# A change to a kernel

A Trainium2 kernel in raw Bass. Each change is traced through the code before it is run; then its result is given, and at the end why.

## The inputs

From the reference program:

~~~python
kernel_name = 'mk_cond_seq_d2_seqx_r8_5b48ae'
~~~

The reference program's inputs, by name, type and shape:

~~~text
x: float32 [32, 128, 128]
cond_1024: float32 [32, 128]
mask_BxSxSx11_ik0: int32 [32, 128, 128, 11]
L0_cond_W_mod: float32 [128, 768]
L0_cond_b_mod: float32 [768]
L0_cond_W_qkv: float32 [128, 3072]
L0_cond_W_out: float32 [1024, 128]
L0_cond_b_out: float32 [128]
L0_cond_W1: float32 [128, 512]
L0_cond_b1: float32 [512]
L0_cond_W2: float32 [512, 128]
L0_cond_b2: float32 [128]
L1_cond_W_self: float32 [128, 256]
L1_cond_b_self: float32 [128]
L1_cond_w_bias: float32 [11]
L1_cond_b_bias: float32 []
L1_cond_Wq: float32 [2, 128, 128]
L1_cond_bq: float32 [2, 128]
L1_cond_Wk: float32 [2, 128, 128]
L1_cond_bk: float32 [2, 128]
L1_cond_Wout: float32 [2, 16, 8, 128]
L1_cond_bout: float32 [2, 128]
~~~

## The kernel

This version passes the check below. Parts that the changes do not touch are left out, as marked.

~~~python
import numpy as np
import concourse.bass as bass
from concourse import mybir
from contextlib import ExitStack
B, T, D = 32, 128, 128
PAIRS = B // 2
HEADS, DH = 16, 64
INNER = HEADS * DH
CHUNKS = INNER // 128
MLP = 512
MCH = MLP // 128
EPS = 1e-5
QSCALE = DH ** -0.5
NG = 20
L = 11
GH, GD = 16, 8
# ... lines 17 to 19 left out
BM = 2 * NG
# ... lines 21 to 29 left out
class Programs:
    def __init__(self, sync=None, gpsimd=None, tensor=None, scalar=None, vector=None, **parts):
        self.sync, self.gpsimd, self.tensor, self.scalar, self.vector = sync, gpsimd, tensor, scalar, vector
        self.parts = parts
class Step:
    def __init__(self, half, par):
        self.half, self.par, self.n = half, par, half * 2 + par
def zero_wait(eng, s, value):
    if not isinstance(value, int) or value > 0:
        eng.wait_ge(s, value)
KEPT = 12
def setup_phase(nc, g, a, ctx):
    def sb(name, shape, dt=F32):
        return ctx.enter_context(nc.sbuf_tensor(name, shape, dt))
    def sem(name):
        return ctx.enter_context(nc.semaphore(name))
# ... lines 46 to 54 left out
    rows = sb("rows_sb", [B, 128])
# ... lines 56 to 108 left out
    def gpsimd(pool):
        pool.memset(g.ident[:], 0.0).then_inc(ident_steps, 1)
        pool.wait_ge(ident_steps, 1)
        pool.affine_select(out=g.ident[:], in_=g.ident[:], compare_op=ALU.not_equal, fill=1.0, base=0,
                           pattern=[[-1, 128]], channel_multiplier=1).then_inc(ident_steps, 1)
# ... lines 114 to 116 left out
    def store_rows(pool):
        pool.wait_ge(g.row_steps, 1)
        pool.dma_start(g.rows_d, rows[:]).then_inc(rows_stored, 16)
# ... lines 120 to 132 left out
    def cast_w1(act):
        act.wait_ge(w1_loaded, 16)
        act.activation(g.w1_hi[:], w1_raw[:], ACT.Copy).then_inc(hi_ready, 1)
    def make_silu(dve):
# ... lines 137 to 141 left out
        dve.tensor_tensor(siluT[:], siluT[:], cT[:], ALU.mult).then_inc(silu_steps, 1)
# ... lines 143 to 155 left out
    def save_rows(dve):
# ... lines 157 to 159 left out
        dve.tensor_scalar(g.modT[:, :, 7], g.modT[:, :, 6], b_outT[:], None, ALU.mult).then_inc(g.gate_cols_made, 1)
        dve.wait_ge(rows_ready, 1)
        dve.tensor_copy(rows[:], row_ps).then_inc(g.row_steps, 1)
    def split(dve, k):
# ... lines 164 to 166 left out
        dve.scalar_tensor_tensor(out=g.wq_lo[:, cols], in0=w_raw[:, cols],
                                 scalar=QSCALE if n < 2 else 1.0,
                                 in1=g.wq_hi[:, cols].bitcast(F32),
                                 op0=ALU.mult, op1=ALU.subtract).then_inc(g.part_split[k], 1)
# ... lines 171 to 189 left out
    def wait_high(pe, steps):
        pe.wait_ge(hi_ready, steps)
    def wait_columns(pe, count):
        pe.wait_ge(cols_saved, count)
    return Programs(sync=sync, gpsimd=gpsimd, tensor=tensor, scalar=scalar, store_rows=store_rows, wait_rows=wait_rows,
# ... lines 195 to 200 left out
def edge_phase(nc, g, ctx):
    def sem(name):
        return ctx.enter_context(nc.semaphore(name))
# ... lines 204 to 216 left out
    MAIN = 16
# ... lines 218 to 220 left out
        at = bass.ds(i * TS, TS) if not isinstance(i, int) else slice(i * TS, i * TS + TS)
        return g.sums[:, which].rearrange("p (j t) -> p j t", j=CELLS // TS)[:, :, at]
    def load(sp, i):
        toks = bass.ds(i * TS, TS) if not isinstance(i, int) else slice(i * TS, i * TS + TS)
        sp.dma_start(raw[:, 0:BM, :].rearrange("p r l -> p (r l)"),
                     adj_p[i][:, :, 0:NG, :].rearrange("b t m l -> t b (m l)")).then_inc(cells_loaded, 16)
        for c in range(ROWCH):
            dst = raw[:, BM + c * TS:BM + c * TS + TS, :].rearrange("p t l -> p (t l)")
            rows = g.adj[8 * c:8 * c + 8, 0:MAIN, toks, :] if c < 4 else g.adj[:, MAIN:NG, toks, :]
            sp.dma_start(dst, rows.rearrange("b m t l -> b m (t l)")).then_inc(cells_loaded, 16)
    def cast(act, i):
        act.wait_ge(cells_loaded, i * (16 * LOADS) + 16 * LOADS)
        zero_wait(act, labels_summed, i)
        act.activation(val, raw, ACT.Copy).then_inc(cells_cast, 1)
# ... lines 235 to 237 left out
    def weigh(pool, i):
        pool.wait_ge(cells_summed, i + 1)
        pool.tensor_tensor(val, val, g.w_bias[:].unsqueeze(1).broadcast_to([128, CELLS, L]),
                           ALU.mult).then_inc(cells_weighted, 1)
# ... lines 242 to 252 left out
    def make_bias(dve):
        first = slice(0, PAIRS * BM)
        dve.tensor_scalar(off, g.sums[:, 0, first], 0.0, NEG, ALU.is_le, ALU.mult).then_inc(off_made, 1)
# ... lines 256 to 268 left out
        for src, at in from_rows(g.bank[0]):
# ... lines 270 to 273 left out
        for src, at in from_rows(g.bank[1]):
# ... lines 275 to 278 left out
    return Programs(load=load, wait_raw_free=wait_raw_free, cast=cast, sum_cells=sum_cells, weigh=weigh, sum_labels=sum_labels,
                    turn_sums=turn_sums, make_bias=make_bias,
                    make_turned_bias=make_turned_bias)
def attention_phase(nc, g, ctx, setup, ffn, graph, edges):
    def sb(name, shape, dt=F32):
        return ctx.enter_context(nc.sbuf_tensor(name, shape, dt))
    def sem(name):
        return ctx.enter_context(nc.semaphore(name))
# ... lines 287 to 335 left out
        return tuple(use for use in BODY if use[0] not in absent)
# ... lines 337 to 339 left out
        bank = bank_of(s, name)
# ... lines 341 to 343 left out
        before = sum(1 for n in range(-1, s.n) for use in uses(n) if counted(use))
# ... lines 345 to 372 left out
    def wait_empty(eng, s, name):
        mine = 0 if name in ("xt0", "xt", "fed") else 1
        zero_wait(eng, bank_free[bank_of(s, name)], count_to(s, name, True) - mine)
# ... lines 376 to 386 left out
        at = bass.ds(s.n * 2, 2) if not isinstance(s.n, int) else slice(2 * s.n, 2 * s.n + 2)
# ... lines 388 to 403 left out
    def sync(sp):
        def body(s):
# ... lines 406 to 408 left out
            if at(s, PAIRS - 2):
                sp.wait_ge(x1_stored, (PAIRS - 3) * 16)
# ... lines 411 to 416 stand in the diff
                load_residual(sp, s)
            if more(s, 1):
# ... lines 419 to 437 left out
    def gpsimd(pool):
# ... lines 439 to 443 left out
        def normalise(s, half, b):
            pool.wait_ge(rsum_ready, unit_of(s, half, b) + 1)
            p = p_of(half, b)
            for grp in range(2):
                heads = slice(4 * grp, 4 * grp + 4)
                pool.tensor_tensor(p[:, heads, :], p[:, heads, :],
                                   p_rsum[:, b, heads].unsqueeze(2).broadcast_to([128, 4, T]),
                                   ALU.mult).then_inc(p_ready, 1)
        def body(s):
# ... lines 453 to 459 left out
            if at(s, PAIRS - 2):
                fed = ffn.parts["pool_steps"](pool)
                fed.set_constants()
# ... lines 463 to 466 left out
        setup.gpsimd(pool)
        pool.memset(ln_const[:, 0], EPS).then_inc(ln_const_set, 1)
# ... lines 469 to 475 stand in the diff
        def last_body():
            fed = ffn.parts["pool_steps"](pool)
# ... lines 478 to 487 left out
    def tensor(pe):
# ... lines 489 to 495 left out
        def project_qk(s, name, parts=(None, None)):
# ... lines 497 to 524 left out
        def scores(s, half, b):
# ... lines 526 to 528 left out
            zero_wait(pe, exp_done, unit_of(s, half, b) * 8 - 8)
            for j in range(4):
                for e in range(2):
                    rows = slice(64 * e, 64 * e + 64)
# ... lines 533 to 690 left out
        half, b = int(name[1]), "ab".index(name[2])
        return v[:, b, half * 512:half * 512 + 512]
    def scalar(act):
        def save(s, name):
            wait_full(act, s, name)
            bank = bank_of(s, name)
            act.activation(qk_dst(name) if name[0] == "q" else v_dst(name), work_ps[bank],
                           ACT.Copy).then_inc(bank_free[bank], 1)
        def save_turned(s, half, b):
# ... lines 700 to 702 left out
            act.activation(pT[b][:, 4:8, :].rearrange("p m t -> p (m t)"), work_ps[bank],
                           ACT.Copy).then_inc(bank_free[bank], 1)
        def exps(s, half, b, first, count):
# ... lines 706 to 708 left out
            for m in range(first, first + count):
                j, e = m // 2, m % 2
                act.activation(p[:, m, :], s_ps[b][:, e, j, :], ACT.Exp,
                               bias=neg_max[:, b, 4 * e + j:4 * e + j + 1],
                               accum_out=p_sum[:, b, m:m + 1]).then_inc(exp_done, 1)
        def body(s):
# ... lines 715 to 731 left out
            if at(s, 0):
                act.wait_ge(g.kept_loaded, KEPT * 16)
                act.activation(g.w_out_hi[:], g.w_out_raw, ACT.Copy).then_inc(w_out_high, 1)
# ... lines 735 to 749 left out
        def last_body():
# ... lines 751 to 767 left out
            for b in range(2):
                at_step, name = weighted_at(LAST, 1, b)
                wait_full(act, at_step, name)
                act.activation(oT_hi[:, 4:8, b, :],
                               work_ps[bank_of(at_step, name)].rearrange("p (c t) -> p c t", c=4),
                               ACT.Copy).then_inc(oT_high, 1)
# ... lines 774 to 789 left out
    def vector(dve):
# ... lines 791 to 799 left out
        def ln_apply(s):
            dve.wait_ge(ln_rstd_made, s.n + 1)
            for b in range(2):
                dve.tensor_scalar(xhat[:, b, :], x_in[:, b, :], meanvar[:, b, 0:1], rstd[:, b:b + 1],
                                  ALU.subtract, ALU.mult).then_inc(xhat_ready, 1)
# ... lines 805 to 868 left out
        def save_v(s, name):
            wait_full(dve, s, name)
            bank = bank_of(s, name)
            dve.tensor_copy(v_dst(name), work_ps[bank]).then_inc(bank_free[bank], 1)
        def body(s):
            prev, nxt, second = step_from(s, -1), step_from(s, 1), step_from(s, 2)
# ... lines 875 to 886 left out
            if more(s, 2):
                ln_moments(second)
                wait_moments(second)
# ... lines 890 to 966 left out
        part = setup.parts
# ... lines 968 to 977 left out
        part["wait_first_columns"](dve)
# ... lines 979 to 1003 left out
    return Programs(sync=sync, gpsimd=gpsimd, tensor=tensor, scalar=scalar, vector=vector,
                    store_last_x1=store_last_x1)
def step_from(s, k):
    return Step(s.half + (s.par + k) // 2, (s.par + k) % 2)
def more(s, k):
    return not isinstance(s.n, int) or 0 <= s.n + k < PAIRS
def at(s, n):
    return isinstance(s.n, int) and s.n == n
def ffn_phase(nc, g, ctx, graph, edges):
    def sb(name, shape, dt=F32):
        return ctx.enter_context(nc.sbuf_tensor(name, shape, dt))
    def sem(name):
        return ctx.enter_context(nc.semaphore(name))
    def sems(name):
        return [sem(f"{name}{n}") for n in range(2)]
# ... lines 1019 to 1038 left out
    out_ps = [g.bank[3][:, 512 * n:512 * n + 2 * T] for n in range(2)]
    x_loaded, res_loaded = sems("f_x_loaded"), sems("f_res_loaded")
# ... lines 1041 to 1054 left out
    out_full = sem("f_out_full")
# ... lines 1056 to 1068 left out
    pair = lambda n: Step(n // 2, n % 2)
    def turn_ps(s):
        return second_turn_ps if at(s, 1) else next_turn_ps
    def sync(sp, store_last_x1=None, steps=False):
# ... lines 1073 to 1089 left out
        run_bodies(sp, body, start=1)
    def gpsimd(pool, steps=False):
# ... lines 1092 to 1101 left out
        def set_constants():
# ... lines 1103 to 1122 left out
        begin = graph.parts["pool_steps"](pool)
# ... lines 1124 to 1130 left out
    def tensor(pe, steps=False):
        def turn(s, dst):
            pe.wait_ge(xhat_ready, s.n * 2 + 2)
            zero_wait(pe, modulated, s.n)
# ... lines 1135 to 1148 left out
        def output(s):
            pe.wait_ge(gelu_done, s.n * 4 + 4)
            zero_wait(pe, gated, s.n - 1)
# ... lines 1152 to 1154 left out
            last.then_inc(out_full, 1)
        def turn_back(s):
            pe.wait_ge(gated, s.n + 1)
            zero_wait(pe, x2_ready, s.n)
            for b in range(2):
                last = pe.transpose(back_ps[:, b * D:b * D + D], gatedT[:, b, :], g.ident[:])
# ... lines 1161 to 1168 left out
        if steps:
# ... lines 1170 to 1174 left out
        begin = graph.parts["tensor_steps"](pe)
# ... lines 1176 to 1183 left out
        edges.parts["turn_sums"](pe, 0)
        pe.wait_ge(gelu_done, PAIRS * 4)
        edges.parts["turn_sums"](pe, 1)
# ... lines 1187 to 1197 stand in the diff
        begin.turn_self(pair(1))
        begin.turn_x(pair(2))
        turn_back(pair(PAIRS - 1))
# ... lines 1201 to 1206 stand in the diff
        act.activation(table_seen[:], g.b1T[:, 0:1], func).then_inc(inc, 1)
    def scalar(act, steps=False):
        def gelu(s, first):
            act.wait_ge(hid_full, s.n * 2 + (first // 2 + 1))
            for c in range(first, first + 2):
                act.activation(hT[:, s.par, c, :], hid_ps[s.par][:, c, :], ACT.Gelu,
                               bias=g.b1T[:, c:c + 1]).then_inc(gelu_done, 1)
        def modulate(s):
            act.wait_ge(mod_cols_ready, s.n + 1)
            act.wait_ge(turned, s.n + 1)
            zero_wait(act, xT_split, s.n * 2)
            for b in range(2):
                last = act.activation(xT[:, b, :], turn_ps(s)[:, b * T:b * T + T], ACT.Identity,
                                      scale=mod_cols[:, s.par, b, 3:4], bias=mod_cols[:, s.par, b, 2:3])
            last.then_inc(modulated, 1)
        def gate(s):
            act.wait_ge(gate_cols_ready, s.n + 1)
            act.wait_ge(out_full, s.n + 1)
            zero_wait(act, turned_back, s.n)
            for b in range(2):
                last = act.activation(gatedT[:, b, :], out_ps[s.par][:, b * T:b * T + T], ACT.Identity,
                                      scale=gate_cols[:, s.par, b, 4:5], bias=gate_cols[:, s.par, b, 5:6])
            last.then_inc(gated, 1)
        def body(s):
# ... lines 1231 to 1234 left out
            if at(s, PAIRS - 2):
                begin.save_xT(pair(0))
            gate(step_from(s, -1))
        if steps:
# ... lines 1239 to 1241 left out
        begin = graph.parts["scalar_steps"](act)
        run_bodies(act, body, stop=PAIRS - 1)
        gelu(pair(PAIRS - 1), 0)
        gelu(pair(PAIRS - 1), 2)
        begin.save_selfT(pair(0))
# ... lines 1247 to 1253 stand in the diff
        gate(pair(PAIRS - 1))
        begin.save_selfT(pair(1))
        begin.weights(pair(0), 0)
# ... lines 1257 to 1263 stand in the diff
            for b in range(2):
                dve.bn_stats(stats[:, b, :], x_in[:, s.par, b, :]).then_inc(stats_made, 1)
# ... lines 1266 to 1269 left out
        def normalise(s):
            dve.wait_ge(rstd_made, s.n + 1)
            for b in range(2):
                dve.tensor_scalar(xhat[:, b, :], x_in[:, s.par, b, :], meanvar[:, b, 0:1], rstd[:, b:b + 1],
                                  ALU.subtract, ALU.mult).then_inc(xhat_ready, 1)
# ... lines 1275 to 1277 left out
        def split(s):
            flat = xT[:].rearrange("p b t -> p (b t)")
            dve.wait_ge(modulated, s.n + 1)
            zero_wait(dve, hid_full, s.n * 2)
# ... lines 1282 to 1284 left out
        def residual(s):
            flat = lambda t: t[:, s.par].rearrange("p b f -> p (b f)")
            dve.wait_ge(res_loaded[s.par], s.half * 16 + 16)
            zero_wait(dve, x2_stored[s.par], s.half * 16)
# ... lines 1289 to 1333 left out
        begin = graph.parts["vector_steps"](dve)
# ... lines 1335 to 1352 left out
    return Programs(sync=sync, gpsimd=gpsimd, tensor=tensor, scalar=scalar, vector=vector,
                    sync_steps=lambda sp: sync(sp, steps=True), pool_steps=lambda pool: gpsimd(pool, True),
# ... lines 1355 to 1357 left out
def graph_phase(nc, g, ctx, edges):
    def sb(name, shape, dt=F32):
        return ctx.enter_context(nc.sbuf_tensor(name, shape, dt))
    def sem(name):
        return ctx.enter_context(nc.semaphore(name))
    def sems(name):
        return [sem(f"{name}{n}") for n in range(2)]
    HC = 128 // NG
    KC = HC * NG
# ... lines 1367 to 1372 stand in the diff
    q_row = sb("g_q_row", [128, 2, 2, D])
    self_nat = sb("g_self", [128, 2, 2, D])
    self_b = sb("g_self_b", [128, 2, 2, D])
    b_gsum = sb("g_b_sum", [128, D])
    xT = sb("g_xT", [128, 2 * T])
    selfT = sb("g_selfT", [128, 2, T])
# ... lines 1379 to 1389 stand in the diff
    r_sum = sb("g_r_sum", [128, 2, 2, GH])
    o = g.late_outputs[:].rearrange("p (s b d f) -> p s b d f", s=2, b=2, d=2)
    o_sum = sb("g_o_sum", [128, 2, D])
    y = sb("g_y", [128, 2, 2, D])
    aff_ps = [g.bank[n][:].rearrange("p (s c) -> p s c", s=2)[:, :, 0:HM]
              .rearrange("p s (d h m) -> p s d h m", d=2, h=GH // 2) for n in range(2)]
    wT_ps = [g.bank[3][:, 0:GCH * T], g.bank[2][:, 512:512 + GCH * T]]
    first_k_ps, next_k_ps = g.bank[2][:, 768:768 + 2 * BM], g.bank[3][:, GCH * T:GCH * T + 2 * BM]
# ... lines 1398 to 1407 stand in the diff
    q_full, q_saved = sem("g_q_full"), sem("g_q_saved")
    k_full, k_saved = sem("g_k_full"), sem("g_k_saved")
    v_full, v_saved = sem("g_v_full"), sem("g_v_saved")
# ... lines 1411 to 1415 left out
    shifted = sem("g_shifted")
    exp_done = sem("g_exp_done")
    wT_full = sems("g_wT_full")
    wT_saved = sems("g_wT_saved")
    out_full = sem("g_out_full")
    r_sum_ready = sem("g_r_sum_ready")
    o_ready = sem("g_o_ready")
    o_added = sem("g_o_added")
    y_ready = sem("g_y_ready")
    last_steps = sem("g_last_steps")
# ... lines 1426 to 1432 stand in the diff
        with eng.Fori(2, PAIRS // 2 - 2) as r:
            body(Step(r, 0))
            body(Step(r, 1))
        for n in range(PAIRS - 4, PAIRS + 1):
# ... lines 1437 to 1475 stand in the diff
                         g.rows_p[s.n].partition_broadcast(128)).then_inc(q_row_loaded[s.par], 16)
        def load_res(s):
# ... lines 1478 to 1486 left out
        def body(s):
# ... lines 1488 to 1490 left out
                load(step_from(s, 4))
            if more(s, -1):
# ... lines 1493 to 1498 stand in the diff
        for n in range(2):
            load_res(Step(0, n))
# ... lines 1501 to 1509 left out
    def gpsimd(pool, steps=False):
        def block_keys(s, b):
            if b == 0:
                pool.wait_ge(k_saved, s.n + 1)
            pool.tensor_tensor(k_block[:, s.par, b], g.blockmask[:].rearrange("p (h m) -> p h m", h=HALF).unsqueeze(1)
                               .broadcast_to([128, 2, HALF, NG]),
                               kT[:, :, b, :].unsqueeze(2).broadcast_to([128, 2, HALF, NG]),
                               ALU.mult).then_inc(k_block_ready, 1)
        def sum_outputs(s):
            pool.wait_ge(o_ready, unit_count(s, 1))
            zero_wait(pool, y_ready, s.n)
# ... lines 1521 to 1524 left out
        def finish(s):
            pool.wait_ge(rectified, s.n + 1)
            pool.wait_ge(res_loaded[s.par], s.half * 16 + 16)
            zero_wait(pool, y_stored[s.par], s.half * 16)
            pool.tensor_tensor(y[:, s.par], o_sum[:], x_res[:, s.par], ALU.add).then_inc(y_ready, 1)
        def add_output_bias(s):
            zero_wait(pool, o_added, s.n * 2 - 2)
            pool.wait_ge(self_saved, s.n + 1)
            pool.tensor_tensor(self_b[:, s.par], self_nat[:, s.par],
                               b_gsum[:].unsqueeze(1).broadcast_to([128, 2, D]), ALU.add).then_inc(self_b_ready, 1)
# ... lines 1535 to 1550 left out
    def tensor(pe, steps=False):
        def turn_x(s):
            pe.wait_ge(x_loaded[s.par], s.half * 16 + 16)
            zero_wait(pe, selfT_saved, s.n)
            if at(s, 1):
                pe.wait_ge(q_saved, 1)
            for b in range(2):
                last = pe.transpose(turns_ps[:, b * T:b * T + T], x_in[:, s.par, b, :], g.ident[:])
            last.then_inc(xT_full, 1)
        def self_features(s):
            pe.wait_ge(xT_saved, s.n + 1)
            zero_wait(pe, q_saved, s.n)
            for b in range(2):
                last = pe.matmul(turns_ps[:, b * D:b * D + D], xT[:, b * T:b * T + T], g.w_self[:, 0, :],
                                 start=True, stop=True)
            last.then_inc(self_full, 1)
        def turn_self(s):
            pe.wait_ge(self_saved, s.n + 1)
            for b in range(2):
                last = pe.transpose(turns_ps[:, b * T:b * T + T], self_nat[:, s.par, b, :], g.ident[:])
            last.then_inc(selfT_full, 1)
        def keys(s):
            pe.wait_ge(selfT_saved, s.n + 1)
            zero_wait(pe, wT_saved[0], unit_count(step_from(s, -2), 1))
            for d in range(2):
                last = pe.matmul(k_ps(s)[:, d * BM:d * BM + BM], g.gqk_w[:, 2 + d, :],
                                 selfT[:, :, 0:NG], start=True, stop=True)
            last.then_inc(k_full, 1)
        def queries(s):
            if more(s, 1) and not at(s, 0):
                pe.wait_ge(xT_saved, s.n + 2)
            for d in range(2):
# ... lines 1583 to 1597 stand in the diff
                pe.wait_ge(q_saved, s.n + 1)
            pe.wait_ge(k_block_ready, unit_count(s, b))
            zero_wait(pe, shifted, unit_count(s, b) - 2)
            for d in range(2):
                for half in range(2):
                    rows = slice(64 * half, 64 * half + 64)
                    last = pe.matmul(aff_ps[b][:, half, d].rearrange("p h m -> p (h m)"), qT[rows, d, b, :],
                                     k_block[rows, s.par, b, d].rearrange("p h m -> p (h m)"), start=True, stop=True)
            last.then_inc(aff_full, 1)
        def turn_w(s, b):
            pe.wait_ge(exp_done, unit_count(s, b))
            if b == 0 and more(s, 1):
                pe.wait_ge(k_saved, s.n + 2)
            for d in range(2):
                zero_wait(pe, wT_saved[d], unit_count(s, b) - 1)
                flat = w[:, b, d].rearrange("p h m -> p (h m)")
                for c in range(GCH):
                    rows = min(KC, HM - c * KC)
                    last = pe.transpose(wT_ps[d][0:rows, c * T:c * T + T], flat[:, c * KC:c * KC + rows],
# ... lines 1617 to 1651 stand in the diff
                weights_v(s, 0)
            if second:
                turn_self(step_from(s, 2))
            if here:
                turn_w(s, 1)
            if at(s, PAIRS - 1):
# ... lines 1658 to 1665 stand in the diff
                keys(step_from(s, 2))
                queries(step_from(s, 2))
            if here:
                weights_v(s, 1)
# ... lines 1670 to 1677 stand in the diff
        def save_xT(s):
            act.wait_ge(xT_full, s.n + 1)
# ... lines 1680 to 1693 stand in the diff
                last = act.activation(qT[:, d].rearrange("p b t -> p (b t)"), turns_ps[:, d * 2 * T:d * 2 * T + 2 * T],
                                      ACT.Identity, bias=q_bias[:, d:d + 1], scale=GSCALE)
            last.then_inc(q_saved, 1)
        def save_k(s):
            zero_wait(act, k_block_ready, s.n * 2)
            act.wait_ge(k_full, s.n + 1)
            for d in range(2):
                last = act.activation(kT[:, d].rearrange("p b m -> p (b m)"), k_ps(s)[:, d * BM:d * BM + BM],
                                      ACT.Identity, bias=g.gqk_b[:, 2 + d:3 + d])
# ... lines 1703 to 1706 left out
        def weights(s, b):
            act.wait_ge(shifted, unit_count(s, b))
            flat = w[:, b].rearrange("p d h m -> p (d h m)")
            act.activation(flat, flat, ACT.Exp).then_inc(exp_done, 1)
        def save_wT(s, b):
            for d in range(2):
                act.wait_ge(wT_full[d], unit_count(s, b))
                full_rows = HM // KC
                act.activation(wT[:, d, 0:full_rows, :].rearrange("p c t -> p (c t)"),
                               wT_ps[d][0:KC, 0:full_rows * T], ACT.Copy)
                rest = HM - full_rows * KC
                act.activation(wT[0:rest, d, full_rows, :], wT_ps[d][0:rest, full_rows * T:GCH * T],
                               ACT.Copy).then_inc(wT_saved[d], 1)
        def body(s):
            here, nxt, second = more(s, 0), more(s, 1), more(s, 2)
            if here:
# ... lines 1723 to 1726 left out
            if second:
                save_selfT(step_from(s, 2))
            if here:
                save_wT(s, 1)
            if more(s, 3):
                save_xT(step_from(s, 3))
# ... lines 1733 to 1744 stand in the diff
        run_bodies(act, body)
    def vector(dve, steps=False):
# ... lines 1747 to 1749 left out
        def save_self(s):
            dve.wait_ge(g.rows_tested, s.n + 1)
            dve.wait_ge(q_row_loaded[s.par], s.half * 16 + 16)
            zero_wait(dve, self_b_ready, s.n - 1)
            dve.wait_ge(self_full, s.n + 1)
            for b in range(2):
                last = dve.scalar_tensor_tensor(out=self_nat[:, s.par, b, :], in0=q_row[:, s.par, b, :],
# ... lines 1757 to 1766 stand in the diff
                last = dve.tensor_tensor(aff_ps[b][:, half], aff_ps[b][:, half],
                                         g.sums[:, :, bias_at(s, b)].unsqueeze(2)
                                         .broadcast_to([128, 2, HALF, NG]), ALU.add)
# ... lines 1770 to 1772 left out
        def row_max(s, b):
            dve.wait_ge(biased, unit_count(s, b))
            dve.reduce_max(by_head(w_max[:, b]), by_half(aff_ps[b]), AX.X).then_inc(max_ready, 1)
        def shift_scores(s, b):
            dve.wait_ge(max_ready, unit_count(s, b))
            dve.tensor_tensor(w[:, b].rearrange("p d (s h) m -> p s d (h m)", s=2),
                              aff_ps[b].rearrange("p s d h m -> p s d (h m)"),
                              w_max[:, b].unsqueeze(2).broadcast_to([128, 2 * GH, NG]),
                              ALU.subtract).then_inc(shifted, 1)
        def invert_sums(s, b):
            dve.wait_ge(out_full, unit_count(s, b))
            dve.reciprocal(r_sum[:, b], out_ps[:, :, :, GD]).then_inc(r_sum_ready, 1)
        def save_out(s, b):
            dve.wait_ge(r_sum_ready, unit_count(s, b))
            dve.tensor_tensor(o[:, s.par, b].rearrange("p d (h v) -> p d h v", h=GH), out_ps[:, :, :, 0:GD],
                              r_sum[:, b].unsqueeze(3).broadcast_to([128, 2, GH, GD]),
                              ALU.mult).then_inc(o_ready, 1)
        def finish_last(s, b):
            out = y[:, s.par, b]
            dve.wait_ge(o_ready, unit_count(s, b))
# ... lines 1793 to 1802 left out
        def body(s):
            here, nxt, second = more(s, 0), more(s, 1), more(s, 2)
            if here:
# ... lines 1806 to 1808 left out
                invert_sums(step_from(s, -1), 1)
                save_out(step_from(s, -1), 1)
# ... lines 1811 to 1820 stand in the diff
                invert_sums(s, 0)
                save_out(s, 0)
            if at(s, PAIRS - 1):
                finish_last(s, 0)
# ... lines 1825 to 1832 stand in the diff
            begin = Kept()
            begin.save_self, begin.add_bias, begin.row_max = save_self, add_bias, row_max
# ... lines 1835 to 1842 stand in the diff
    with ExitStack() as ctx:
        def sb(name, shape, dt=F32):
            return ctx.enter_context(nc.sbuf_tensor(name, shape, dt))
        g = Kept()
        g.rows_d = nc.dram_tensor("rows_scratch", (B, D), F32, kind="Internal").ap()
        x1_d = nc.dram_tensor("x1_scratch", (B, T, D), F32, kind="Internal").ap()
        x2_d = nc.dram_tensor("x2_scratch", (B, T, D), F32, kind="Internal").ap()
# ... lines 1850 to 1858 left out
        g.w_out_hi = sb("w_out_hi", [128, CHUNKS, D], F32R)
        g.w_out_lo = sb("w_out_lo", [128, CHUNKS, D], F32R)
        g.gate_cols_made = ctx.enter_context(nc.semaphore("gate_cols_made"))
        g.late_blocks = sb("late_blocks", [128, 2 * 2 * 2 * GH * NG])
        g.late_weights = sb("late_weights", [128, 2 * 2 * GH * NG])
        g.late_outputs = sb("late_outputs", [128, 2 * 2 * 2 * GH * GD])
# ... lines 1865 to 1868 left out
        g.w2 = sb("w2_sb", [128, MCH, D])
        g.w_self = sb("w_self_sb", [128, 2, D])
        g.b_selfT = sb("b_selfT_sb", [128, 1])
        g.nonzero = sb("nonzero_rows", [128, B])
        g.rows_summed = ctx.enter_context(nc.semaphore("rows_summed"))
        g.rows_tested = ctx.enter_context(nc.semaphore("rows_tested"))
# ... lines 1875 to 1881 stand in the diff
        g.blockmask = sb("blockmask", [128, GH // 2 * NG])
        g.kept_loaded = ctx.enter_context(nc.semaphore("kept_loaded"))
# ... lines 1884 to 1889 left out
        g.sums = sb("edge_sums", [128, 2, PAIRS * BM + ROWCH * T])
        g.edges_made = ctx.enter_context(nc.semaphore("edges_made"))
        g.wide = sb("wide", [128, CHUNKS * 2 * 2 * T])
        g.bank = [ctx.enter_context(nc.psum_tensor(f"banks{n}", [128, 1024], F32)) for n in range(4)]
        setup = setup_phase(nc, g, a, ctx)
        edges = edge_phase(nc, g, ctx)
        graph = graph_phase(nc, g, ctx, edges)
        ffn = ffn_phase(nc, g, ctx, graph, edges)
        attention = attention_phase(nc, g, ctx, setup, ffn, graph, edges)
        with nc.Block() as block:
            @block.sync
            def _(sp):
                attention.sync(sp)
                ffn.sync(sp, attention.parts["store_last_x1"])
                graph.sync(sp)
# ... lines 1905 to 1915 left out
            def _(act):
                attention.scalar(act)
                ffn.scalar(act)
                graph.scalar(act)
            @block.vector
            def _(dve):
                attention.vector(dve)
                ffn.vector(dve)
                graph.vector(dve)
def kernel(**inputs):
    import numpy as _np
# ... lines 1927 to 1930 left out
    t = {k: _np.asarray(v) for k, v in inputs.items()}
    gqk = _np.stack([t["L1_cond_Wq"][0], t["L1_cond_Wq"][1], t["L1_cond_Wk"][0], t["L1_cond_Wk"][1]])
    gb = _np.stack([t["L1_cond_bq"][0], t["L1_cond_bq"][1], t["L1_cond_bk"][0], t["L1_cond_bk"][1]])
    laid = {
        "x": t["x"], "cT": t["cond_1024"].T, "mask": t["mask_BxSxSx11_ik0"],
        "w_mod": t["L0_cond_W_mod"], "b_mod": t["L0_cond_b_mod"],
        "b_modT": t["L0_cond_b_mod"].reshape(6, D).T,
        "w_qkv": t["L0_cond_W_qkv"], "w_out": t["L0_cond_W_out"], "b_out": t["L0_cond_b_out"],
        "w1": t["L0_cond_W1"], "b1T": t["L0_cond_b1"].reshape(MCH, 128).T,
        "w2": t["L0_cond_W2"], "b2T": t["L0_cond_b2"].reshape(D, 1),
# ... lines 1941 to 1947 stand in the diff
    arrays, a = {}, {}
    for name, value in laid.items():
        value = _np.ascontiguousarray(value)
        arrays[f"in_{name}"] = value
        ap = nc.dram_tensor(f"in_{name}", value.shape, _mybir.dt.from_np(value.dtype), kind="ExternalInput").ap()
        a[name] = ap
    a["out"] = nc.dram_tensor("out_0", (B, T, D), F32, kind="ExternalOutput").ap()
# ... lines 1955 to 1957 left out
~~~

## The check

Each version is built for the chip and then run in the instruction-level simulator with its race detector on. The run must end, and the outputs must be finite and agree with the reference within bounds. A version can fail by a data race, a semaphore race, a deadlock, NaN or inf, wrong values, a read of memory that it has not written, or a refusal by the build. The simulator fills memory that was never written with NaN and refuses most reads of bytes that still belong to an earlier tile.

## Change 1, to the kernel above

~~~diff
--- before.py
+++ after.py
@@ -411,6 +411,7 @@
                 fed = ffn.parts["sync_steps"](sp)
                 fed.load(F0)
                 fed.load(F1)
+                graph.parts["clear_images"](sp)
             if more(s, -1):
                 wait_free(sp, s, "out")
                 sp.dma_start(g.x1_p[s.n - 1], x1[:]).then_inc(x1_stored, 16)
@@ -469,7 +470,6 @@
         pool.memset(ln_const[:, 1], -0.5).then_inc(ln_const_set, 1)
         pool.wait_ge(ln_const_set, 2)
         rstd_of(FIRST)
-        graph.parts["mask_values"](pool)
         normalise(FIRST, 0, 0)
         rstd_of(Step(0, 1))
         setup.parts["store_rows"](pool)
@@ -1187,11 +1187,13 @@
         pe.wait_ge(x2_ready, PAIRS - 2)
         begin.keys(pair(0))
         begin.queries(pair(0))
+        begin.values(pair(0))
         output(pair(PAIRS - 2))
         begin.turn_x(pair(1))
         pe.wait_ge(g.edges_made, 2)
         begin.affinity(pair(0), 0)
         begin.self_features(pair(1))
+        begin.wait_values(2)
         output(pair(PAIRS - 1))
         begin.wait_keys(1)
         turn_back(pair(PAIRS - 2))
@@ -1201,6 +1203,8 @@
         begin.affinity(pair(0), 1)
         begin.keys(pair(1))
         begin.queries(pair(1))
+        begin.values(pair(1))
+        begin.wait_values(4)
         pe.wait_ge(x2_ready, PAIRS)
     def load_table(act, func, inc):
         act.wait_ge(g.kept_loaded, KEPT * 16)
@@ -1247,7 +1251,7 @@
         begin.save_k(pair(0))
         begin.wait_constants()
         begin.save_q(pair(0))
-        begin.copy_keys(pair(0))
+        begin.save_v(pair(0))
         gate(pair(PAIRS - 2))
         begin.save_xT(pair(1))
         load_table(act, ACT.Exp, tables_loaded)
@@ -1257,7 +1261,7 @@
         begin.save_xT(pair(2))
         begin.save_k(pair(1))
         begin.save_q(pair(1))
-        begin.copy_keys(pair(1))
+        begin.save_v(pair(1))
     def vector(dve, steps=False):
         def moments(s):
             dve.wait_ge(x_loaded[s.par], s.half * 16 + 16)
@@ -1367,6 +1371,7 @@
     GCH = -(-GH // HC)
     HM = GH * NG
     GW = GD + 1
+    VW = 2 * GCH * GW
     FILL = 5
     x_in = sb("g_x_in", [128, 2, 2, D])
     x_res = sb("g_x_res", [128, 2, 2, D])
@@ -1379,11 +1384,11 @@
     q_bias = sb("g_q_bias", [128, 2])
     qT = sb("g_qT", [128, 2, 2, T])
     kT = sb("g_kT", [128, 2, 2, NG])
-    kvT6 = sb("g_kvT6", [128, 2, 2, HC, NG])
     HALF = GH // 2
     k_block = g.late_blocks[:, 0:8 * HALF * NG].rearrange("p (s b d h m) -> p s b d h m", s=2, b=2, d=2, h=HALF)
-    v_mask = sb("g_v_mask", [KC, GH, GD])
-    v_block = sb("g_v_block", [KC, 2, 2, 2, GH, GW])
+    kvT = sb("g_kvT", [128, 2, NG])
+    v_rows = sb("g_v_rows", [BM, HC, 2, GCH, GW])
+    v_block = sb("g_v_block", [KC, 2, 2, HC, 2, GCH, GW])
     w = g.late_weights[:].rearrange("p (b d h m) -> p b d h m", b=2, d=2, h=GH)
     w_max = sb("g_w_max", [128, 2, 2 * GH])
     wT = sb("g_wT", [KC, 2, GCH, T])
@@ -1398,10 +1403,14 @@
     turns_ps = g.bank[2][:, 0:512]
     vo_ps = g.bank[3][:, 512:1024]
     out_ps = vo_ps[:, 0:2 * GH * GW].rearrange("p (d h v) -> p d h v", d=2, h=GH)
+    v_ps = vo_ps[0:BM, 0:2 * HC * GCH * GD].rearrange("p (d s c v) -> p d s c v", d=2, s=HC, c=GCH)
     x_loaded, res_loaded, q_row_loaded = sems("g_x_loaded"), sems("g_res_loaded"), sems("g_q_row_loaded")
     y_stored = sems("g_y_stored")
     self_b_ready = sem("g_self_b_ready")
-    kv6_ready = sem("g_kv6_ready")
+    kv_saved = sem("g_kv_saved")
+    v_image_cleared = sem("g_v_image_cleared")
+    v_stored, v_loaded = sems("g_v_stored"), sems("g_v_loaded")
+    v_cleared = sem("g_v_cleared")
     xT_full, xT_saved = sem("g_xT_full"), sem("g_xT_saved")
     self_full, self_saved = sem("g_self_full"), sem("g_self_saved")
     selfT_full, selfT_saved = sem("g_selfT_full"), sem("g_selfT_saved")
@@ -1426,7 +1435,6 @@
     last_ready = sem("g_last_ready")
     rectified = sem("g_rectified")
     consts_set = sem("g_consts_set")
-    mask_steps = sem("g_mask_steps")
     def run_bodies(eng, body):
         for n in range(4):
             body(Step(n // 2, n % 2))
@@ -1437,39 +1445,46 @@
             body(Step(n // 2, n % 2))
     def k_ps(s):
         return first_k_ps if at(s, 0) else next_k_ps
-    def values_at(s, b):
-        bank = (g.bank[0], turns_ps)[b] if at(s, PAIRS - 1) else vo_ps
-        return bank[0:KC, 0:2 * GH * GD].rearrange("p (d h v) -> p d h v", d=2, h=GH)
     def unit_count(s, b):
         return s.n * 2 + (b + 1)
     def bias_at(s, b):
         at = s.n * BM + b * NG
         return slice(at, at + NG) if isinstance(s.n, int) else bass.ds(at, NG)
-    def mask_values(pool):
-        pool.memset(v_mask[:], 1.0).then_inc(mask_steps, 1)
-        pool.wait_ge(mask_steps, 1)
-        steps = 1
-        for c in range(GCH):
-            heads = min(HC, GH - c * HC)
-            part = v_mask[:, c * HC:c * HC + heads, :]
-            for base, mult, step_h in ((0, 1, -NG), (NG - 1, -1, NG)):
-                pool.affine_select(out=part, in_=part, compare_op=ALU.is_ge, fill=0.0, base=base,
-                                   pattern=[[step_h, heads], [0, GD]], channel_multiplier=mult
-                                   ).then_inc(mask_steps, 1)
-                steps += 1
-                pool.wait_ge(mask_steps, steps)
+    ROW = HC * VW
+    DIAGONAL = NG * ROW + VW
+    v_image = nc.dram_tensor("v_image", (2, 2, HC * DIAGONAL), F32, kind="Internal").ap()
+    def v_whole(n):
+        return v_image[n][:, 0:KC * ROW].rearrange("b (p e) -> p b e", e=ROW)
+    def v_diagonal(n, b):
+        blocks = v_image[n, b].rearrange("(s x) -> s x", x=DIAGONAL)[:, 0:NG * ROW]
+        return blocks.rearrange("s (m e) -> m s e", e=ROW)[:, :, 0:VW]
     def set_constants(dve):
         dve.wait_ge(g.kept_loaded, KEPT * 16)
-        dve.wait_ge(mask_steps, 1 + 2 * GCH)
-        for n in range(2):
-            for b in range(2):
-                dve.tensor_copy(v_block[:, n, b, :, :, GD],
-                                v_mask[:, :, 0].unsqueeze(1).broadcast_to([KC, 2, GH]))
+        dve.memset(v_rows[:], 1.0)
+        dve.memset(v_block[:], 0.0).then_inc(v_cleared, 1)
         dve.tensor_scalar(q_bias[:], g.gqk_b[:, 0:2], GSCALE, None, ALU.mult)
         dve.tensor_tensor(b_gsum[:], g.b_gout[:, 0:D], g.b_gout[:, D:2 * D], ALU.add).then_inc(b_gouts_added, 1)
         dve.wait_ge(b_gouts_added, 1)
         dve.tensor_tensor(b_gsum[:], b_gsum[:], g.b_self[:], ALU.add).then_inc(consts_set, 1)
+    def clear_images(sp):
+        sp.wait_ge(v_cleared, 1)
+        for n in range(2):
+            sp.dma_start(v_whole(n),
+                         v_block[:, n].rearrange("p b s d c v -> p b (s d c v)")).then_inc(v_image_cleared, 16)
     def sync(sp):
+        def move_values(s):
+            if at(s, 0):
+                sp.wait_ge(v_image_cleared, 2 * 16)
+            zero_wait(sp, v_loaded[s.par], s.half * 16)
+            sp.wait_ge(v_saved, s.n * 2 + 2)
+            for b in range(2):
+                sp.dma_start(v_diagonal(s.par, b),
+                             v_rows[b * NG:b * NG + NG].rearrange("p s d c v -> p s (d c v)")
+                             ).then_inc(v_stored[s.par], 16)
+            sp.wait_ge(v_stored[s.par], s.half * 32 + 32)
+            zero_wait(sp, out_full, unit_count(step_from(s, -2), 1))
+            sp.dma_start(v_block[:, s.par].rearrange("p b s d c v -> p b (s d c v)"),
+                         v_whole(s.par)).then_inc(v_loaded[s.par], 16)
         def load(s):
             sp.dma_start(x_in[:, s.par], g.x2_p[s.n]).then_inc(x_loaded[s.par], 16)
             sp.dma_start(q_row[:, s.par],
@@ -1493,6 +1508,8 @@
                 store(step_from(s, -1))
                 if more(s, 1):
                     load_res(step_from(s, 1))
+            if more(s, 2):
+                move_values(step_from(s, 2))
         for n in range(2):
             sp.wait_ge(g.x2_stored[n], 16)
             load(Step(0, n))
@@ -1583,15 +1600,10 @@
                 last = pe.matmul(turns_ps[:, d * 2 * T:d * 2 * T + 2 * T], g.gqk_w[:, d, :],
                                  selfT[:].rearrange("p b t -> p (b t)"), start=True, stop=True)
             last.then_inc(q_full, 1)
-        def values(s, b):
-            pe.wait_ge(kv6_ready, s.n + 1)
-            if at(s, PAIRS - 1) and b == 1:
-                pe.wait_ge(q_saved, PAIRS)
-            elif at(s, PAIRS - 1):
-                pe.wait_ge(shifted, unit_count(s, 0))
-            else:
-                zero_wait(pe, o_ready, unit_count(s, b) - 1)
-            pe.matmul(values_at(s, b).rearrange("p d h v -> p (d h v)"), kvT6[:, s.par, b].rearrange("p h m -> p (h m)"),
+        def values(s):
+            zero_wait(pe, o_ready, unit_count(step_from(s, -2), 0))
+            pe.wait_ge(kv_saved, s.n + 1)
+            pe.matmul(v_ps.rearrange("p d s c v -> p (d s c v)"), kvT[:].rearrange("p b m -> p (b m)"),
                       g.gout_w[:].rearrange("p d v -> p (d v)"), start=True, stop=True).then_inc(v_full, 1)
         def affinity(s, b):
             if b == 0:
@@ -1617,35 +1629,30 @@
                                         g.ident[:])
                 last.then_inc(wT_full[d], 1)
         def weights_v(s, b):
-            pe.wait_ge(v_saved, unit_count(s, b))
-            if at(s, PAIRS - 1):
-                pe.wait_ge(o_ready, unit_count(s, b) - 1)
+            if b == 0:
+                pe.wait_ge(v_loaded[s.par], s.half * 16 + 16)
+            zero_wait(pe, o_ready, unit_count(s, b) - 1)
+            if b == 1 and more(s, 2):
+                pe.wait_ge(v_saved, s.n * 2 + 6)
             for d in range(2):
                 pe.wait_ge(wT_saved[d], unit_count(s, b))
                 for c in range(GCH):
                     rows = min(KC, HM - c * KC)
                     heads = slice(c * HC, c * HC + rows // NG)
-                    last = pe.matmul(out_ps[:, d, heads, :].rearrange("p h v -> p (h v)"),
-                                     wT[0:rows, d, c, :],
-                                     v_block[0:rows, s.par, b, d, heads, :].rearrange("p h v -> p (h v)"),
-                                     start=True, stop=True)
+                    last = pe.matmul(out_ps[:, d, heads, :], wT[0:rows, d, c, :],
+                                     v_block[0:rows, s.par, b, 0:rows // NG, d, c, :], start=True, stop=True)
             last.then_inc(out_full, 1)
         def multiply_identity():
             for n in range(FILL):
                 pe.matmul(g.bank[0][:, 512:640], g.ident[:], g.ident[:], start=True, stop=True)
         def body(s):
             here, nxt, second = more(s, 0), more(s, 1), more(s, 2)
-            if at(s, PAIRS - 1):
-                values(s, 0)
-                values(s, 1)
             if here:
                 turn_w(s, 0)
             if at(s, PAIRS - 1):
                 multiply_identity()
             if second:
                 self_features(step_from(s, 2))
-            if here and not at(s, PAIRS - 1):
-                values(s, 0)
             if nxt:
                 affinity(step_from(s, 1), 0)
             if here:
@@ -1658,8 +1665,8 @@
                 multiply_identity()
             if more(s, 3):
                 turn_x(step_from(s, 3))
-            if here and not at(s, PAIRS - 1):
-                values(s, 1)
+            if second:
+                values(step_from(s, 2))
             if nxt:
                 affinity(step_from(s, 1), 1)
             if second:
@@ -1670,8 +1677,9 @@
         if steps:
             begin = Kept()
             begin.turn_x, begin.self_features, begin.turn_self = turn_x, self_features, turn_self
-            begin.keys, begin.queries, begin.affinity = keys, queries, affinity
+            begin.keys, begin.queries, begin.values, begin.affinity = keys, queries, values, affinity
             begin.wait_keys = lambda count: pe.wait_ge(k_saved, count)
+            begin.wait_values = lambda count: pe.wait_ge(v_saved, count)
             return begin
         run_bodies(pe, body)
     def scalar(act, steps=False):
@@ -1680,14 +1688,16 @@
             act.activation(xT[:], turns_ps[:, 0:2 * T], ACT.Copy).then_inc(xT_saved, 1)
         def save_selfT(s):
             act.wait_ge(selfT_full, s.n + 1)
-            zero_wait(act, kv6_ready, s.n)
+            act.activation(kvT[:], turns_ps[:, 0:2 * T].rearrange("p (b t) -> p b t", b=2)[:, :, 0:NG], ACT.Identity,
+                           bias=g.b_selfT[:]).then_inc(kv_saved, 1)
             act.activation(selfT[:].rearrange("p b t -> p (b t)"), turns_ps[:, 0:2 * T], ACT.Identity,
                            bias=g.b_selfT[:]).then_inc(selfT_saved, 1)
-        def copy_keys(s):
-            act.wait_ge(selfT_saved, s.n + 1)
-            zero_wait(act, v_full, unit_count(step_from(s, -2), 1))
-            act.activation(kvT6[:, s.par], selfT[:, :, 0:NG].unsqueeze(2).broadcast_to([128, 2, HC, NG]),
-                           ACT.Copy).then_inc(kv6_ready, 1)
+        def save_v(s):
+            act.wait_ge(v_full, s.n + 1)
+            for n in range(2):
+                zero_wait(act, v_stored[n], (s.half + (1 if n < s.par else 0)) * 32)
+            for d in range(2):
+                act.activation(v_rows[:, :, d, :, 0:GD], v_ps[:, d], ACT.Copy).then_inc(v_saved, 1)
         def save_q(s):
             act.wait_ge(q_full, s.n + 1)
             for d in range(2):
@@ -1733,12 +1743,12 @@
             if nxt:
                 weights(step_from(s, 1), 0)
             if second:
+                save_v(step_from(s, 2))
                 save_k(step_from(s, 2))
                 save_q(step_from(s, 2))
-                copy_keys(step_from(s, 2))
         if steps:
             begin = Kept()
-            begin.save_xT, begin.save_selfT, begin.copy_keys = save_xT, save_selfT, copy_keys
+            begin.save_xT, begin.save_selfT, begin.save_v = save_xT, save_selfT, save_v
             begin.save_k, begin.save_q, begin.weights = save_k, save_q, weights
             begin.wait_constants = lambda: act.wait_ge(consts_set, 1)
             return begin
@@ -1757,10 +1767,6 @@
                                                 scalar=nonzero_row(s, b), in1=turns_ps[:, b * D:b * D + D],
                                                 op0=ALU.mult, op1=ALU.add)
             last.then_inc(self_saved, 1)
-        def save_v(s, b):
-            dve.wait_ge(v_full, unit_count(s, b))
-            dve.tensor_tensor(v_block[:, s.par, b, :, :, 0:GD], values_at(s, b),
-                              v_mask[:].unsqueeze(1).broadcast_to([KC, 2, GH, GD]), ALU.mult).then_inc(v_saved, 1)
         def add_bias(s, b):
             dve.wait_ge(aff_full, unit_count(s, b))
             for half in range(2):
@@ -1811,10 +1817,7 @@
             if at(s, PAIRS):
                 finish_last(step_from(s, -1), 1)
             if here:
-                save_v(s, 0)
                 shift_scores(s, 1)
-            if at(s, PAIRS - 1):
-                save_v(s, 1)
             if second:
                 save_self(step_from(s, 2))
             if here:
@@ -1825,8 +1828,6 @@
             if nxt:
                 add_bias(step_from(s, 1), 0)
                 row_max(step_from(s, 1), 0)
-            if here and not at(s, PAIRS - 1):
-                save_v(s, 1)
             if nxt:
                 shift_scores(step_from(s, 1), 0)
         if steps:
@@ -1835,8 +1836,8 @@
             begin.shift_scores = shift_scores
             return begin
         run_bodies(dve, body)
-    return Programs(sync=sync, gpsimd=gpsimd, tensor=tensor, scalar=scalar, vector=vector, mask_values=mask_values,
-                    set_constants=set_constants,
+    return Programs(sync=sync, gpsimd=gpsimd, tensor=tensor, scalar=scalar, vector=vector,
+                    clear_images=clear_images, set_constants=set_constants,
                     pool_steps=lambda pool: gpsimd(pool, True), tensor_steps=lambda pe: tensor(pe, True),
                     scalar_steps=lambda act: scalar(act, True), vector_steps=lambda dve: vector(dve, True))
 def build(nc, a):
@@ -1875,7 +1876,7 @@
         g.b_self = sb("b_self_sb", [128, D])
         g.gqk_w = sb("gqk_w", [128, 4, D])
         g.gqk_b = sb("gqk_b", [128, 4])
-        g.gout_w = sb("gout_w", [128, 2, GH * GD])
+        g.gout_w = sb("gout_w", [128, 2, 18 * GD])
         g.b_gout = sb("b_gout_sb", [128, 2 * D])
         g.w_bias = sb("w_bias_sb", [128, L])
         g.b_bias = sb("b_bias_sb", [128, 1])
@@ -1941,7 +1942,8 @@
         "w_selfT": t["L1_cond_W_self"].T, "b_self": t["L1_cond_b_self"],
         "w_bias": t["L1_cond_w_bias"], "b_bias": t["L1_cond_b_bias"].reshape(1),
         "gqkT": gqk.transpose(2, 0, 1), "gbT": gb.T,
-        "w_goutT": t["L1_cond_Wout"].transpose(3, 0, 1, 2).reshape(D, 2, GH * GD),
+        "w_goutT": _np.pad(t["L1_cond_Wout"].transpose(3, 0, 1, 2), ((0, 0), (0, 0), (0, 2), (0, 0)))
+        .reshape(D, 2, 3, 6, GD).transpose(0, 1, 3, 2, 4).reshape(D, 2, 18 * GD),
         "b_gout": t["L1_cond_bout"].reshape(2 * D),
         "blockmask": _np.kron(_np.tile(_np.eye(GH // 2), (2, 1)), _np.ones((GD, NG))).astype(_np.float32),
     }
~~~

### Trace

1. Hunks in order.
- Attention sync at PAIRS-2: `clear_images(sp)` added. Attention gpsimd: `mask_values` removed.
- ffn tensor: `values(pair(0))`, `wait_values(2)`, `values(pair(1))`, `wait_values(4)`. ffn scalar: `save_v` replaces `copy_keys`.
- Graph tiles: `kvT6` and `v_mask` go; `kvT`, `v_rows`, a reshaped `v_block` and `v_ps` over `vo_ps` (bank[3] columns 512 on) come. Semaphores kv_saved, v_image_cleared, v_stored[2], v_loaded[2], v_cleared; kv6_ready and mask_steps go.
- DRAM `v_image`, its two views, new `set_constants`, `clear_images`, `move_values`.
- Tensor `values` per pair; `weights_v` waits and operands. Scalar `save_selfT`, `save_v`. DVE `save_v` removed.
- `gout_w` becomes [128, 2, 144], with a padded and permuted host layout.

2. Sizes. HC=6, KC=120, GCH=3, HM=320, GW=9, VW=54, ROW=324, DIAGONAL=6534; one image is 39204 elements. `v_whole` uses 120*324=38880. Diagonal element (s,m) begins at s*6534+m*324 = (20s+m)*324+54s, which is row 20s+m, column 54s. The last run, s=5, m=19, ends at 38880, inside the cleared region. Each slot s thus fills its own 20 rows, the block diagonal wanted. SBUF per partition: v_block 4608 to 5184 B, kvT 160, v_rows 1296, gout_w +128, against 1920+512 removed: net -272 B.

3. Do head orders agree? The host pads 16 heads to 18, reshapes to (3,6) and transposes to (s,c). `v_ps` is "d s c v", so h=c*6+s. `weights_v` takes `v_block[0:rows, s.par, b, 0:rows // NG, d, c, :]` against heads c*6 on: c=0,1 use 120 rows and 6 slots; c=2 uses 80 rows and 4 slots, so pad heads are not selected. The wT row order is (h,m), matching 20s+m. Column GD comes from `dve.memset(v_rows[:], 1.0)`, and `save_v` writes only 0:GD. The sum column stays 1 on the diagonal and 0 elsewhere.

4. Operand rules. `values`: kvT [128,40] stationary, 288 moving columns, output 40 partitions in one bank (limit 512). `weights_v` output is 6*9 contiguous columns, moving operand step 54 between slots. `save_v` has three free dims in and out. The DMAs step partitions in dim 0 only: `v_rows[b * NG:...]` is [20][6][54], `v_block` is [120][2][324]. All touch SBUF and DRAM, never PSUM. Legal on the Trainium skill's SBUF page, which takes partitions from dim 0 alone.

5. First writes. v_rows is memset on DVE without an increment; `consts_set` is on later DVE work, and VectorE is strict FIFO by the Trainium skill's PSUM page. ACT runs `wait_constants` before `save_v(pair(0))`, and SP reads after v_saved. The memset of v_block carries v_cleared, and `clear_images` waits for it. `move_values(0)` waits v_image_cleared 32, the full total of two DMAs, before overwriting the diagonal or v_block. Every byte read has a writer.

6. Is vo_ps free for the early values? ffn `out_ps[1]` is bank[3] 512:768, the same place. values(0) waits kv_saved 1; ACT increments it in save_selfT(0), after bodies up to 14 and so after gate(13), the last reader of out_ps[1]. output(15) overwrites it after `wait_values(2)`, when both save_v reads have ended. values(1) waits kv_saved 2, from save_selfT(1), which follows gate(15). weights_v(0,0) comes after `wait_values(4)`. output(14) uses columns 0:256, a different 2 KiB bank. No conflict.

7. Steady state for vo_ps, s=5. weights_v(5,0) waits o_ready 10. values(7) waits unit_count(5,0)=11, so DVE has finished save_out(5,0) and, before it, invert_sums(5,0). weights_v(5,1) waits v_saved 16; save_v(7) makes the total 2*8=16. So PE writes, ACT reads, DVE reads in turn. At n=14,15 `more(s, 2)` is false and no values run.

8. Image and row traffic, par=1, half=3, s=7. save_v waits v_stored[0] >= 4*32 and v_stored[1] >= 3*32: all stores through step 6. The store waits v_loaded[1] >= 48, the third load (step 5). It issues two DMAs and waits 128, the full sum; the dependent load waits for completion as the Trainium skill's DMA page requires. The load into v_block[1] also waits out_full 12, the last matmul of step 5. weights_v(7,0) waits v_loaded[1] 64. Later `v_stored` increments cannot meet an earlier wait, because the next stores need the next save_v, which needs the prior stores.

9. kvT is single. save_selfT(s+1) waits selfT_full, raised by turn_self(s+1), behind values(s) on PE. Matmuls complete in program order, so the old kvT has been read. The two ACT reads of turns_ps end before selfT_saved, which guards PE reuse.

10. Removed waits. DVE save_v waited v_full, possibly ordering w reuse. Now shift_scores(s,1) follows invert_sums(s-1,1), which waits out_full of weights_v(s-1,1), after turn_w(s-1,1) on PE. shift_scores(s+1,0) follows invert_sums(s,0) similarly. In PE, weights_v(s,0) precedes turn_w(s,1), so wT reuse holds. The last-pair values in bank[0] and turns_ps are gone together with their readers.

11. Cycle hunt. In body(s) PE: weights_v(s,0), turn_self(s+2), turn_w(s,1), values(s+2), keys, queries, weights_v(s,1). ACT reaches save_v(s+2) after weights(s+1,0), which needs shift_scores(s+1,0); that needs affinity(s+1,0), earlier on PE, and save_out(s,0). save_v(s+2) needs the stores of s+1, issued in SP body(s-1) after store(s-2). SP's out_full wait there is for weights_v(s-1,1). No cycle.

12. Who calls move_values(0) and (1)? The printed call is `move_values(step_from(s, 2))`, and the printed run_bodies begins at n=0. Without those calls ACT's save_v(1), waiting v_stored[0] 32, would stop. The remaining SP prologue is left out. `load(step_from(s, 4))` likewise reaches only step 4 from body(0), while only load(0) and load(1) are printed, so the hidden prologue must supply steps 2 and 3; bodies at n=-2 and -1 would do both, and `at(s, 0)` in move_values fits that. Not settled by printed lines.

13. Does `sp.wait_ge(v_cleared, 1)` at PAIRS-2 block? The DVE call of set_constants is left out. Before v_cleared it now waits only for kept_loaded, which ACT already awaits at step 0. If the call came after DVE's attention work, SP would stall that work; the printed lines do not place it.

14. Weighing. No printed line gives a race, uninitialised read, illegal operand or wrong layout. The riskiest new access is values(s+2) writing the bank that holds out_ps; `zero_wait(pe, o_ready, unit_count(step_from(s, -2), 0))` and the v_saved wait in weights_v close it. The remaining risk is a hang from the two unseen placements. Forecast: it passes.

Verdict before the run: it passes the check (chance of passing: 77 in 100).

### Result

The version passed the check.

## Why change 1 passed

A near version failed with a data race:

~~~text
PsumBankConflict: PSUM bank conflict (core 0): PE WRITE(banks2) and the earlier Activation READ(banks2) both use PSUM bank 4, partitions 0-31, and nothing orders them: the earlier instruction is Activation instruction #902 and engine PE is only synchronized with Activation instructions through #901.
Prior Instruction I-4792 : ACT Activation out=[dt.float32@g_kvT_set:[[40, 128], [1, 40]]] in=[dt.float32@banks2_set:[[1024, 128], [128, 2], [1, 20]], dt.float32@b_selfT_sb_set:[[1, 128], [1, 1]], 1, 0] func=ActivationFunctionType.Identity  update:S[g_kv_saved]++1
[cut]
~~~

From that version to this one (the hunks that bear on the fault; 9 others are left out):

~~~diff
--- before.py
+++ after.py
@@ -1668,5 +1673,4 @@
                 keys(step_from(s, 2))
                 queries(step_from(s, 2))
-                values(step_from(s, 2))
             if here:
                 weights_v(s, 1)
@@ -1684,8 +1689,8 @@
         def save_selfT(s):
             act.wait_ge(selfT_full, s.n + 1)
+            act.activation(kvT[:], turns_ps[:, 0:2 * T].rearrange("p (b t) -> p b t", b=2)[:, :, 0:NG], ACT.Identity,
+                           bias=g.b_selfT[:]).then_inc(kv_saved, 1)
             act.activation(selfT[:].rearrange("p b t -> p (b t)"), turns_ps[:, 0:2 * T], ACT.Identity,
                            bias=g.b_selfT[:]).then_inc(selfT_saved, 1)
-            act.activation(kvT[:], turns_ps[:, 0:2 * T].rearrange("p (b t) -> p b t", b=2)[:, :, 0:NG], ACT.Identity,
-                           bias=g.b_selfT[:]).then_inc(kv_saved, 1)
         def save_v(s):
             act.wait_ge(v_full, s.n + 1)
~~~

The tightest place is `turns_ps`, the first 512 columns of `g.bank[2]` (PSUM bank 4 in the message), which several producers share. ACT now reads it twice in `save_selfT`: once into `kvT`, once into `selfT`. PE learns that these reads are over from `selfT_saved`: `keys` has `pe.wait_ge(selfT_saved, s.n + 1)` before `queries` overwrites the bank, and `turn_x` of the next step has `zero_wait(pe, selfT_saved, s.n)`. That count covers both reads only because the `kvT` activation, with its `kv_saved` increment, now stands before the `selfT` activation that raises `selfT_saved`.

The near version had the two the other way round. Its message names the pair: a PE write of banks2 against ACT instruction #902, the activation that reads banks2 into `g_kvT` and increments `g_kv_saved`, with PE synchronized only through #901. #901 is likely the `selfT` activation. There `selfT_saved` was raised by the activation ahead of the `kvT` read, so nothing ordered the `kvT` read before the write. The rule comes from the message: PE may write a bank's 32-partition quadrant only when synchronized past its last reader.

Here `values(step_from(s, 2))` also stands before `queries` in the body, and waits on `kv_saved`, but that alone would not cover the read: `turn_x(step_from(s, 3))` writes `turns_ps` ahead of it, and before the loop `begin.queries(pair(0))` still precedes `begin.values(pair(0))`. The new sharing of `vo_ps` is held by the `o_ready` and `v_saved` waits.

On a chip. No chip run of this version is shown, and a pass in the simulator leaves that open.

The trace in hindsight. The forecast was right. Step 9 closed the place where the near version broke: "The two ACT reads of turns_ps end before selfT_saved, which guards PE reuse"; steps 6 and 7 closed `vo_ps`.

Step 10's "after turn_w(s-1,1) on PE" style of ordering is not at issue, but step 14 named `vo_ps` as riskiest, whereas the recorded failure was in `turns_ps`.

Step 2's total, "net -272 B", holds on a recount. The removed `kvT6` is 2*2*6*20*4 = 1920 B and `v_mask` 512 B; the additions are 576+160+1296+128 = 2160 B, giving 2160-2432 = -272 B. 

Steps 12 and 13 rested on left-out lines, the SP prologue and the place of `set_constants`; the pass settles both for the simulator.

To carry over. When a second reader of a shared PSUM bank is added on one engine, check that the semaphore on which the bank's next writer waits is not raised by a read before the last.
